# A change to a kernel

A Trainium2 kernel in raw Bass. Each change is traced through the code before it is run; then its result is given, and at the end why.

## The inputs

From the reference program:

~~~python
kernel_name = 'mk_sandwich_d2_jaxref_r8_494bf6'
~~~

The reference program's inputs, by name, type and shape:

~~~text
L0_attn_video: float32 [8, 512, 128]
L0_attn_Wq: float32 [128, 128]
L0_attn_bq: float32 [128]
L0_attn_Wk: float32 [128, 128]
L0_attn_bk: float32 [128]
L0_attn_Wv: float32 [128, 128]
L0_attn_bv: float32 [128]
L0_attn_Wo: float32 [128, 128]
L0_attn_bo: float32 [128]
L0_attn_proj: float32 [32, 8]
L0_attn_W1: float32 [512, 128]
L0_attn_b1: float32 [512]
L0_attn_W2: float32 [128, 512]
L0_attn_b2: float32 [128]
L0_attn_g2: float32 [128]
L0_attn_be2: float32 [128]
L0_attn_g3: float32 [128]
L0_attn_be3: float32 [128]
L0_ffn_in_proj_w: float32 [384, 128]
L0_ffn_in_proj_b: float32 [384]
L0_ffn_out_proj_w: float32 [128, 128]
L0_ffn_out_proj_b: float32 [128]
L0_ffn_gate_w: float32 [8, 128]
L0_ffn_gate_b: float32 [8]
L0_ffn_expert_w: float32 [8, 128, 128]
L0_ffn_expert_b: float32 [8, 128]
L0_ffn_ln1_w: float32 [128]
L0_ffn_ln1_b: float32 [128]
L0_ffn_ln2_w: float32 [128]
L0_ffn_ln2_b: float32 [128]
L1_attn_Wq: float32 [128, 128]
L1_attn_Wk: float32 [128, 128]
L1_attn_Wv: float32 [128, 128]
L1_attn_Wo: float32 [128, 128]
L1_attn_We: float32 [16, 128]
L1_ffn_gate_W: float32 [8, 128]
L1_ffn_w1_e: float32 [8, 128, 512]
L1_ffn_w3_e: float32 [8, 128, 512]
L1_ffn_w2_e: float32 [8, 512, 128]
L1_ffn_w1_s: float32 [8, 128, 64]
L1_ffn_w3_s: float32 [8, 128, 64]
L1_ffn_w2_s: float32 [8, 64, 128]
~~~

## The kernel

This version passes the check below. Parts that the changes do not touch are left out, as marked.

~~~python
from contextlib import ExitStack
import concourse.bass as bass
from concourse import mybir
F32 = mybir.dt.float32
F32R = mybir.dt.float32r
BF16 = mybir.dt.bfloat16
I32, U32 = mybir.dt.int32, mybir.dt.uint32
ALU = mybir.AluOpType
ACT = mybir.ActivationFunctionType
AXX = mybir.AxisListType.X
RMAX = bass.bass_isa.ReduceOp.max
B, S, D = 8, 512, 128
P = 128
T = S // P
# ... lines 15 to 18 left out
NE = 8
# ... lines 20 to 74 left out
def clear(nc, sems):
    with nc.Block() as block:
        @block.gpsimd
        def _(pool):
# ... lines 79 to 84 left out
def performer_layer(nc, X, ident, w, consts, padded):
    ctx = ExitStack()
    with ctx:
# ... lines 88 to 118 left out
        y_ready, yb_ready, yT_ps, yT_ready = sem("y_ready"), sem("yb_ready"), sem("yT_ps"), sem("yT_ready")
# ... lines 120 to 159 left out
        def _(sp):
            late = slice(LANES * T, B * T)
            sp.dma_start(X[:, late, :], consts["video"].rearrange("b (t p) d -> p (b t) d", p=P)[:, late, :]).then_inc(x_loaded, 16)
# ... lines 163 to 172 left out
        def _(pe):
# ... lines 174 to 203 left out
            def project(f):
                if f == 0:
                    pe.wait_ge(first_loaded, 16 * len(first_loads))
                pe.wait_ge(yT_ready, f + 1)
# ... lines 208 to 326 left out
        def _(pool):
# ... lines 328 to 391 left out
        def _(dve):
# ... lines 393 to 398 left out
            def moments(k, c):
                ch.sync()
                for t in range(T):
                    last = nc.vector.bn_aggr(mv[k][:, c, t, :], stats[k][:, t, :])
                ch.do(last)
                ch.sync()
                nc.vector.tensor_scalar_add(mv[k][:, c, :, 1], mv[k][:, c, :, 1], EPS).then_inc(var_ready[k], 1)
            def offsets(k, c):
                dve.wait_ge(rstd_ready[k], c + 1)
                nc.vector.scalar_tensor_tensor(nb[k][:, c], mv[k][:, c, :, 0], -1.0, rstd[k][:, c], ALU.mult, ALU.mult).then_inc(nb_ready[k], 1)
# ... lines 409 to 524 left out
        def _(act):
            def normalise(k, c, dst, src, signal):
                act.wait_ge(nb_ready[k], c + 1)
                for t in range(T):
                    last = nc.scalar.activation(dst[:, t, :], src[:, t, :], ACT.Identity, scale=rstd[k][:, c, t:t + 1], bias=nb[k][:, c, t:t + 1])
                last.then_inc(signal, 1)
# ... lines 531 to 535 left out
            def keep_input(f):
# ... lines 537 to 539 left out
                nc.scalar.activation(yT[:], bank("yT", f)[:], ACT.Copy).then_inc(yT_ready, 1)
            def keep_projected(f):
# ... lines 542 to 552 left out
                nc.scalar.activation(v[f % 2][:], by_token(bank("v", f)), ACT.Copy).then_inc(v_ready, 1)
            def keep_lengths(f):
# ... lines 555 to 557 left out
                nc.scalar.activation(dgT[:], bank("dg", f)[0:64, :], ACT.Copy, scale=0.5 * DH ** -0.5).then_inc(dgT_ready, 1)
            def place_lengths(f):
# ... lines 560 to 563 left out
                nc.scalar.activation(dg[f % 2][:], bank("dgt", f)[:, 0:T * 64].rearrange("p (t k) -> p t k", t=T), ACT.Copy).then_inc(dg_ready, 1)
# ... lines 565 to 579 left out
            def keep_contexts(m):
                act.wait_ge(cx_ps, m + 1)
                nc.scalar.activation(cx[:], bank("cx", m)[:, 0:2 * P].rearrange("p (k m) -> p k m", k=2), ACT.Copy).then_inc(cx_ready, 1)
            def keep_x1(e):
# ... lines 584 to 586 left out
                nc.scalar.activation(x1T[:], bank("x1T", e)[:], ACT.Copy).then_inc(x1T_ready, 1)
# ... lines 588 to 627 left out
def attention_layer(nc, X, Y, ident, w, consts, causal):
# ... lines 629 to 650 left out
    with ctx:
# ... lines 652 to 676 left out
        cut, cutT = sb("cut", [P, 2, GH * T], F32R), sb("cutT", [P, 32], F32R)
# ... lines 678 to 685 left out
        if causal:
            bq, bk, bv = sb("bq", [P, 1]), sb("bk", [P, 1]), sb("bv", [P, D])
            cos, sin = sb("cos", [P, T, D]), sb("sin", [P, T, D])
            bo, gain, shift = sb("bo", [P, D]), sb("gain", [P, D]), sb("shift", [P, D])
# ... lines 690 to 709 left out
        yT_ps, yT_ready, rT_ps, rT_ready = sem("yT_ps"), sem("yT_ready"), sem("rT_ps"), sem("rT_ready")
# ... lines 711 to 738 left out
        def _(sp):
# ... lines 740 to 745 left out
            def copies(dst, rows):
                for k, part in ((0, 0), (2, 1), (4, 2)):
                    sp.dma_start(dst[k:k + 2].rearrange("k p s -> p k s"), rows[:, part:part + 2].bitcast(F32)).then_inc(stored, 16)
# ... lines 749 to 799 left out
        def _(pool):
# ... lines 801 to 810 left out
            def turn(c, k):
                if c == 0 and k == 0:
                    pool.wait_ge(loaded, 16 * len(loads))
                if k == 0:
                    pool.wait_ge(y_ready, c + 1)
                    if c:
                        pool.wait_ge(rot_ready, c)
                    pair = lambda ap: ap.rearrange("p t (k two) -> p (t k) two", two=2)
                    for m in range(2):
                        last = nc.gpsimd.tensor_tensor(pair(turned[:])[:, :, m], pair(tokens(c))[:, :, 1 - m], pair(sin[:])[:, :, m], ALU.mult)
                    last.then_inc(turned_ready, 1)
                if c < 2:
                    return
                if k == 1:
                    pool.wait_ge(rT_ps, c)
                    ch.do(nc.gpsimd.tensor_tensor(rot[:], tokens(c), cos[:], ALU.mult))
                if k == 2:
                    pool.wait_ge(turned_ready, c + 1)
                    ch.sync()
                    nc.gpsimd.tensor_tensor(rot[:], rot[:], turned[:], ALU.add).then_inc(rot_ready, 1)
# ... lines 831 to 848 left out
            def finish(a, k):
                if k == 0:
                    pool.wait_ge(z_ready, a + 1)
                if causal:
                    if k == 0:
                        ch.do(nc.gpsimd.tensor_tensor(z[:], z[:], bc(gain[:], T), ALU.mult))
                    else:
                        ch.sync()
                        nc.gpsimd.tensor_tensor(Y[:, a * T:(a + 1) * T, :], z[:], bc(shift[:], T), ALU.add).then_inc(done, 1)
# ... lines 858 to 921 left out
        def _(dve):
            ch = Chain(dve, dve_steps, 0, None)
            ch.start(0)
            def moments(c, k):
                if k == 0:
                    for t in range(T):
                        last = nc.vector.bn_stats(stats[:, t, :], X[:, c * T + t, :])
                    ch.do(last)
                if k == 1:
                    ch.sync()
                    for t in range(T):
                        last = nc.vector.bn_aggr(mv[:, c, t, :], stats[:, t, :])
                    ch.do(last)
                if k == 2:
                    ch.sync()
                    nc.vector.tensor_scalar_add(mv[:, c, :, 1], mv[:, c, :, 1], EPS).then_inc(var_ready, 1)
            def offsets(c):
                dve.wait_ge(rstd_ready, c + 1)
                nc.vector.scalar_tensor_tensor(nb[:, c], mv[:, c, :, 0], -1.0, rstd[:, c], ALU.mult, ALU.mult).then_inc(nb_ready, 1)
# ... lines 941 to 1025 left out
            if causal:
                dve.wait_ge(masks_loaded, 16)
                nc.vector.tensor_copy(maskb[:], maskf[:])
                nc.vector.tensor_copy(identb[:], ident[:]).then_inc(masks_ready, 1)
            for b in rounds:
                c, a = b + 2, b - 1
                for h in range(STEPS):
# ... lines 1033 to 1042 left out
                    if within(c):
# ... lines 1044 to 1047 left out
                        if c >= 2 and h == OFFSETS:
                            offsets(c)
# ... lines 1050 to 1059 left out
        def _(act):
            def normalise(c):
                act.wait_ge(nb_ready, c + 1)
                if c and not causal:
                    act.wait_ge(yT_ps, c)
                for t in range(T):
                    last = nc.scalar.activation(tokens(c)[:, t, :], X[:, c * T + t, :], ACT.Identity, scale=rstd[:, c, t:t + 1],
                                                bias=nb[:, c, t:t + 1])
                last.then_inc(y_ready, 1)
            def keep_turned(c):
                act.wait_ge(yT_ps, c + 1)
                nc.scalar.activation(yT[:], bank("yT", c)[:], ACT.Copy).then_inc(yT_ready, 1)
            def keep_rotated(c):
                act.wait_ge(rT_ps, c + 1)
                nc.scalar.activation(rT[:], bank("rT", c)[:], ACT.Copy).then_inc(rT_ready, 1)
            def keep_projected(c, k):
# ... lines 1076 to 1081 left out
                else:
                    last = nc.scalar.activation(qk[:, k], src[:], ACT.Copy, scale=1.0 if k else SCALE)
                last.then_inc(qk_kept, 1)
            def keep_context(c):
# ... lines 1086 to 1088 left out
                for k, scale in ((0, 0.1), (1, 1.0)):
                    nc.scalar.activation(cc[:, k], bank("c", c)[0:CE, :], ACT.Copy, scale=scale).then_inc(c_kept, 1)
            def keep_values(c):
# ... lines 1092 to 1094 left out
                nc.scalar.activation(V[:, c % VR * T:(c % VR + 1) * T, :], by_token(bank("v", c)), ACT.Copy).then_inc(v_ready, 1)
# ... lines 1096 to 1101 left out
            def keep_out(b, hf):
# ... lines 1103 to 1105 left out
                nc.scalar.activation(oe[:, hf], o_bank[:], ACT.Copy).then_inc(kept, 1)
            def keep_heads(a, hf):
# ... lines 1108 to 1110 left out
                nc.scalar.activation(ot[:, hf], bank(f"o{hf}", a)[:], ACT.Copy).then_inc(ot_ready, 1)
            def keep_attended(a):
                act.wait_ge(oT_ps, a + 1)
                nc.scalar.activation(oT[:], bank("oT", a)[:], ACT.Copy).then_inc(oT_ready, 1)
            def keep_output(a):
                act.wait_ge(wo_ps, a + 1)
                nc.scalar.activation(r[:], by_token(bank("wo", a)), ACT.Copy).then_inc(r_ready, 1)
# ... lines 1118 to 1124 left out
            for b in rounds:
                c, a = b + 2, b - 1
                for h in range(STEPS):
# ... lines 1128 to 1131 left out
                    if within(c):
                        if h == NORM:
                            normalise(c)
# ... lines 1135 to 1161 left out
        def _(pe):
            pe.wait_ge(loaded, 16 * len(loads))
            def vacated(name, b, k=0):
# ... lines 1165 to 1171 left out
                if before == "yT":
                    pe.wait_ge(yT_ready, b + 1)
# ... lines 1174 to 1187 left out
            def turn_tokens(c):
                pe.wait_ge(y_ready, c + 1)
                vacated("yT", c)
                for t in range(T):
                    last = nc.tensor.transpose(tile(bank("yT", c), t), tokens(c)[:, t, :], ident[:])
                last.then_inc(yT_ps, 1)
            def turn_rotated(c):
                pe.wait_ge(rot_ready, c + 1)
                vacated("rT", c)
                for t in range(T):
                    last = nc.tensor.transpose(tile(bank("rT", c), t), rot[:, t, :], ident[:])
                last.then_inc(rT_ps, 1)
            def project(c, k):
                if causal:
                    pe.wait_ge(rT_ready, c + 1)
                else:
                    pe.wait_ge(yT_ready, c + 1)
# ... lines 1205 to 1207 left out
            def project_values(c):
                pe.wait_ge(yT_ready, c + 1)
# ... lines 1210 to 1216 left out
            def turn_out(a, hf):
                pe.wait_ge(kept, a * 2 + hf + 1)
                vacated(f"o{hf}", a)
                for t in range(T):
                    last = nc.tensor.transpose(tile(bank(f"o{hf}", a), t), oe[:, hf, t * P:(t + 1) * P], ident[:])
                last.then_inc(o_ps, 1)
            def turn_back(a):
                pe.wait_ge(o_used, a * 2 + 2)
                vacated("oT", a)
                for t in range(T):
                    last = nc.tensor.transpose(tile(bank("oT", a), t), o[:, t, :], ident[:])
# ... lines 1228 to 1236 left out
            def score(b, g, j, t):
                n = (g * GH + j) * T + t
                if causal and b == n == 0:
                    pe.wait_ge(masks_ready, 1)
                if j == 0 and t == 0:
                    pe.wait_ge(stack[g], (b + 1) * NL * 16)
                vacated("s", b, n)
                keys = P * (t + 1) if causal else S
                out = bank("s", b, n)
                last = nc.tensor.matmul(out[:, 0:keys], qst[0:KS, g, j, t * P:(t + 1) * P], kst[0:KS, g, j, 0:keys],
                                        start=True, stop=not causal)
                if causal:
                    last = nc.tensor.matmul(out[:, keys - P:keys], identb[:], maskb[:], start=False, stop=True)
                last.then_inc(s_ready, 1)
            def scores_by_key(b, g, j, u):
# ... lines 1252 to 1256 left out
                elif u == 0:
# ... lines 1258 to 1279 left out
            for b in rounds:
                c, a = b + 2, b - 1
                for h in range(STEPS):
                    g, j, u = h // 8, h // 2 % GH, h % 2
                    ahead, behind = group(b, g + 2), group(b, g - 1)
                    if within(ahead[0]):
                        score(*ahead, j, 2 * u)
                    if within(b):
                        scores_by_key(b, g, j, u)
                    if within(ahead[0]):
                        score(*ahead, j, 2 * u + 1)
# ... lines 1291 to 1345 left out
def gate_tokens(nc, SRC, ident, w, consts, GATES, prefix, experts=None, halves=None, values=None):
    ctx = ExitStack()
    with ctx:
# ... lines 1349 to 1358 left out
        small = [ctx.enter_context(nc.psum_tensor(f"{prefix}small{L}", [P, 512], F32)) for L in lanes]
# ... lines 1360 to 1380 left out
        lg_ready, e_ready, gates_ready = sem("lg_ready"), sem("e_ready"), sem("gates_ready")
# ... lines 1382 to 1386 left out
        def _(sp):
# ... lines 1388 to 1397 left out
        def _(pool):
# ... lines 1399 to 1406 left out
        def _(act):
            with act.Fori(0, IT) as i:
                for L in lanes:
                    to = bass.ds((i * WIDE + L) * S, S)
                    act.wait_ge(yT_ps[L], i + 1)
                    nc.scalar.activation(yf[L][:], y_bank[L][:], ACT.Copy).then_inc(yf_ready[L], 1)
                    kept = halves[0][:, to] if halves else values[:, to]
                    nc.scalar.activation(kept, y_bank[L][:], ACT.Copy).then_inc(yT_kept[L], 1)
            if halves:
                for e in range(FIRST):
                    act.wait_ge(staged[e], 48)
                    nc.scalar.activation(high[:, e], stage[e][:], ACT.Copy).then_inc(high_ready, 1)
            else:
                act.wait_ge(lg_ready, 1)
                nc.scalar.activation(lg[:], lg[:], ACT.Exp).then_inc(e_ready, 1)
                with act.Fori(0, IT) as i:
                    for L in lanes:
                        act.wait_ge(gT_ps[L], i + 1)
                        nc.scalar.activation(gT[L][:], small[L][0:NE, :], ACT.Copy).then_inc(gT_ready[L], 1)
        @block.vector
        def _(dve):
            ch = Chain(dve, dve_steps, PER, passed)
            with dve.Fori(0, IT) as i:
# ... lines 1430 to 1451 left out
                for L in lanes:
                    dve.wait_ge(gate_ps[L], i + 1)
                    logits = small[L][:, 0:T * NE].rearrange("p (t e) -> p t e", e=NE)
                    if halves:
                        ch.do(nc.vector.tensor_copy(GATES[:, tiles[L], 0:NE], logits))
                    else:
                        ch.do(nc.vector.tensor_tensor(lg[:, tiles[L], :], logits, bc(gb[:], T), ALU.add))
# ... lines 1459 to 1464 left out
            else:
                ch.start(0, IT * PER)
                ch.sync()
                shift_logits(nc, ch, lg, red).then_inc(lg_ready, 1)
# ... lines 1469 to 1482 left out
        def _(pe):
            with pe.Fori(0, IT) as i:
                for L in lanes:
                    pe.wait_ge(y_ready[L], i + 1)
                    for t in range(T):
                        last = nc.tensor.transpose(y_bank[L][:, t * P:(t + 1) * P], y[L][:, t, :], ident[:])
# ... lines 1489 to 1498 left out
            if not halves:
                pe.wait_ge(lg_ready, 1)
                with pe.Fori(0, IT) as i:
                    for L in lanes:
                        pe.wait_ge(gl_ready[L], i + 1)
                        for t in range(T):
                            last = nc.tensor.transpose(small[L][0:NE, t * P:(t + 1) * P], gl[L][:, t, :], ident[:])
# ... lines 1506 to 1514 left out
def mixture_weights(nc, ctx, w, consts):
    sb = lambda name, shape: ctx.enter_context(nc.sbuf_tensor("mo_" + name, shape, F32))
    loaded = ctx.enter_context(nc.semaphore("mo_loaded"))
    we, gw, gb, order, gain, shift = sb("we", [P, NE * D]), sb("gw", [P, NE]), sb("gb", [P, NE]), sb("order", [P, NE]), sb("gain", [P, D]), sb("shift", [P, D])
    loads = [(we, w["expertT"]), (gw, w["gateT"]), (gb, w["gate_b"]), (order, consts["order"]), (gain, w["ln2_w"]), (shift, w["ln2_b"])]
    with nc.Block() as block:
        @block.sync
        def _(sp):
            for dst, src in loads:
                sp.dma_start(dst[:], src).then_inc(loaded, 16)
    return we, gw, gb, order, gain, shift, loaded, len(loads)
def mixture_layer(nc, X, Y, ident, weights, w, consts):
    DX = 5
# ... lines 1528 to 1535 left out
    we, gw, gb, order, gain, shift, mix_loaded, n_loads = weights
    ctx = ExitStack()
    with ctx:
# ... lines 1539 to 1570 left out
        def _(sp):
            sp.dma_start(eb[:], w["expert_b"]).then_inc(eb_loaded, 16)
        @block.tensor
        def _(pe):
            def turn(c):
                if c >= 2:
                    pe.wait_ge(xT_ready, c)
                for t in range(T):
                    last = nc.tensor.transpose(tile(turned(c), t), Y[:, c * T + t, :], ident[:])
                last.then_inc(xT_ps, 1)
            def logits(c):
# ... lines 1582 to 1605 left out
            turn(0)
            turn(1)
            logits(0)
            logits(1)
            for b in range(B):
                ahead = b % GB == 0 and b + GB < B
                for t in range(T):
                    experts(b, t)
                    if ahead and t == 0:
                        turn(b + 2)
                    if ahead and t == 1:
                        logits(b + 2)
                        turn(b + 3)
                    if ahead and t == 2:
                        logits(b + 3)
        @block.gpsimd
        def _(pool):
# ... lines 1623 to 1643 left out
            def affine(a):
# ... lines 1645 to 1647 left out
                nc.gpsimd.tensor_tensor(n1[a % 2][:], n1[a % 2][:], bc(shift[:], T), ALU.add).then_inc(y_ready, 1)
# ... lines 1649 to 1660 left out
        def _(dve):
# ... lines 1662 to 1675 left out
            def gate(G, i):
                tiles = slice(G * GT, (G + 1) * GT)
                l, p = lg[:, tiles, :], tmp[:, tiles, :]
                top, low = red[:, tiles, 0], red[:, tiles, 1]
                if i not in (1, 4):
                    dve.wait_ge(dve_steps, gate_step[G])
                if i == 1:
                    dve.wait_ge(lp_ready, (G + 1) * GB)
# ... lines 1684 to 1688 left out
                if i == 4:
                    dve.wait_ge(exp_ready, G + 1)
# ... lines 1691 to 1713 left out
                gate_step[G] = ch.n
# ... lines 1715 to 1734 left out
            def moments(a, k):
                if k == 0:
                    dve.wait_ge(z_ready, a + 1)
                    for t in range(T):
                        last = nc.vector.bn_stats(stats[:, t, :], z[a % 2][:, t, :])
                    ch.do(last)
                if k == 1:
                    ch.sync()
                    for t in range(T):
                        last = nc.vector.bn_aggr(mv[:, a, t, :], stats[:, t, :])
                    ch.do(last)
                if k == 2:
                    ch.sync()
                    nc.vector.tensor_scalar_add(mv[:, a, :, 1], mv[:, a, :, 1], EPS).then_inc(var_ready, 1)
            def offsets(a):
                dve.wait_ge(rstd_ready, a + 1)
                nc.vector.scalar_tensor_tensor(nb[:, a], mv[:, a, :, 0], -1.0, rstd[:, a], ALU.mult, ALU.mult).then_inc(nb_ready, 1)
# ... lines 1752 to 1768 left out
            def residual(a):
                dve.wait_ge(n2_ready, a + 1)
                x = X[:, a * T:(a + 1) * T, :]
# ... lines 1772 to 1776 left out
            for b in rounds:
                for s in range(SLOTS):
# ... lines 1779 to 1787 left out
                    if within(b - 1):
                        for i, slot in enumerate((STATS, AGGR, EPS_SLOT)):
                            if s == slot:
                                moments(b - 1, i)
                        if s == OFFSETS:
                            offsets(b - 1)
# ... lines 1794 to 1803 left out
        def _(act):
            def keep_turned(c):
                act.wait_ge(xT_ps, c + 1)
                nc.scalar.activation(xT[:, c], turned(c), ACT.Copy).then_inc(xT_ready, 1)
            def exponentials(G):
                tiles = slice(G * GT, (G + 1) * GT)
                act.wait_ge(shifted, G + 1)
                nc.scalar.activation(lg[:, tiles, :], lg[:, tiles, :], ACT.Exp).then_inc(exp_ready, 1)
            def weigh(b, t):
# ... lines 1813 to 1818 left out
                for k in range(AX):
                    e = DX + k
                    last = nc.scalar.activation(aw[b % 2][:, k, t, :], pb[n % BANKS][:, e * D:(e + 1) * D], ACT.Copy,
                                                scale=gates[:, n, e:e + 1])
                last.then_inc(weighted, 1)
            def normalise(a):
                act.wait_ge(nb_ready, a + 1)
                if a >= 2:
                    act.wait_ge(n2_ready, a - 1)
                for t in range(T):
                    last = nc.scalar.activation(n1[a % 2][:, t, :], z[a % 2][:, t, :], ACT.Identity, scale=rstd[:, a, t:t + 1],
                                                bias=nb[:, a, t:t + 1])
                last.then_inc(n1_ready, 1)
# ... lines 1832 to 1842 left out
            for b in rounds:
                ahead = b % GB == 0 and b + GB < B
                for t in range(T):
# ... lines 1846 to 1849 left out
                    if within(b - 2) and t == 0:
                        normalise(b - 2)
# ... lines 1852 to 1855 left out
def routed_layer(nc, X, ident, w, consts, out, padded):
    FRONT = 8
    NT, SEG, NONE = 23, B * S, 1 << 20
    G, GN = 2, B * T // 2
    DX = D + 2
# ... lines 1861 to 1866 left out
    routed_before = lambda i: sum(1 for k, _ in TILES[:i] if k == "routed")
    M = N * FC
    ctx = ExitStack()
    with ctx:
# ... lines 1871 to 1873 left out
            return sems[-1]
        sb = lambda name, shape, dt=F32: ctx.enter_context(nc.sbuf_tensor("sw_" + name, shape, dt))
        ps = lambda name: ctx.enter_context(nc.psum_tensor("sw_" + name, [P, 512], F32))
# ... lines 1877 to 1884 stand in the diff
        YT, rows = sb("YT", [P, B * S]), sb("rows", [P, B * T, 2, DX])
        lg, tmp = sb("lg", [P, B * T, NE]), sb("tmp", [P, B * T, NE])
        hot, red = sb("hot", [P, 2, B * T, NE]), sb("red", [P, B * T, 2])
        mask, cbs = ([sb(f"{n}{g}", [P, P], BF16) for g in range(G)] for n in ("mask", "cbs"))
        rank, picked, slots = sb("rank", [P, GN, NE]), sb("picked", [P, B * T, 2]), sb("slots", [P, B * T, 2], U32)
# ... lines 1890 to 1901 left out
        chosen = [rows[:, b * T:(b + 1) * T, :, 0:D] for b in range(B)]
# ... lines 1903 to 1907 left out
        flip_ps, yT_ready, logit_ps = sem("flip_ps"), sem("yT_ready"), sem("logit_ps")
        lg_ready, e_ready, mask_ready, gate_ready = sem("lg_ready"), sem("e_ready"), sem("mask_ready"), sem("gate_ready")
        cb_ps, cb_ready, rank_ps, slots_ready, where_ready = (sem(n) for n in ("cb_ps", "cb_ready", "rank_ps", "slots_ready", "where_ready"))
# ... lines 1911 to 1913 left out
        g_ps, u_ps, silu_ready, hf_ready, hh_ready, hl_ready, d_used = (sem(n) for n in ("g_ps", "u_ps", "silu_ready", "hf_ready", "hh_ready", "hl_ready", "d_used"))
# ... lines 1915 to 1919 left out
        levels, tri, number, offset = marks[:, 0:NE], marks[:, NE:NE + 64], marks[:, NE + 64:NE + 64 + NT], marks[:, NE + 64 + NT:]
        nines = lambda ap: ap.rearrange("p (a e) -> p a e", e=NE)
        tile = lambda bank, t: bank[:, t * P:(t + 1) * P]
# ... lines 1923 to 1929 stand in the diff
        def _(sp):
            def load_weights(s, expert):
                if s >= 2:
                    sp.wait_ge(wl_ready, s - 1)
                sp.dma_start(raw[s % 2][:], w["all"][expert]).then_inc(w_loaded[s % 2], 16)
            def store(b):
                sp.wait_ge(done, b + 1)
                sp.dma_start(out[b].rearrange("(t p) d -> p t d", p=P), X[:, b * T:(b + 1) * T, :]).then_inc(out_stored, 16)
# ... lines 1938 to 1962 left out
                store(b)
            sp.wait_ge(out_stored, B * 16)
        @block.tensor
# ... lines 1966 to 1978 stand in the diff
                    last = nc.tensor.matmul(place, YT[:, n * P:(n + 1) * P], gw[:], start=True, stop=True)
                last.then_inc(logit_ps, 1)
            def ranks(g):
# ... lines 1982 to 1985 left out
                nc.tensor.matmul(t_in[:, g * 256:g * 256 + P], mask[g][:], ones[:], start=True, stop=True)
                place = t_in[:, g * 256 + P:g * 256 + 2 * P]
# ... lines 1988 to 1992 left out
                if g == G - 1:
                    for k in range(G):
                        last = nc.tensor.matmul(t_in[:, 0:NE], cbs[k][:], same[:, 0:NE], start=k == 0, stop=k == G - 1)
# ... lines 1996 to 1998 left out
            def up(m):
# ... lines 2000 to 2005 left out
                if m >= 2:
                    pe.wait_ge(silu_ready, m - 1)
                    pe.wait_ge(hf_ready, m - 1)
                tokens = (xh[i % 2][:], xl[i % 2][:])
                mm3(nc, g_bank[m % 2][:], both(uses[i], 0, c), tokens).then_inc(g_ps, 1)
                mm3(nc, u_bank[m % 2][:], both(uses[i], 1, c), tokens).then_inc(u_ps, 1)
            def down(m):
# ... lines 2013 to 2021 stand in the diff
            def turn_in(i):
                j = TILES[i][1]
# ... lines 2024 to 2028 left out
                for t in range(T):
                    last = nc.tensor.transpose(tile(t_in, t), xin[j % XR][:, t, 0:D], ident[:])
                last.then_inc(in_ps, 1)
            def turn_out(i):
# ... lines 2033 to 2057 stand in the diff
                    turn_out(i - 2)
                if i + 1 < N and is_routed(i + 1) and c == turning(i + 1):
                    turn_in(i + 1)
            turn_out(N - 1)
        @block.scalar
        def _(act):
            def normalise(b):
                act.wait_ge(nb_ready, b + 1)
                for t in range(T):
                    last = nc.scalar.activation(rows[:, b * T + t, 0, 0:D], X[:, b * T + t, :], ACT.Identity, scale=rstd[:, b, t:t + 1],
                                                bias=nb[:, b, t:t + 1])
# ... lines 2069 to 2075 stand in the diff
                    act.wait_ge(d_used, FC * (last_use[s - WR] + 1))
                nc.scalar.activation(wh[s % WR][:], raw[s % 2][:], ACT.Copy).then_inc(wh_ready, 1)
            def exponent(g):
                act.wait_ge(lg_ready, g + 1)
                part = lg[:, g * GN:(g + 1) * GN, :]
                nc.scalar.activation(part, part, ACT.Exp).then_inc(e_ready, 1)
            def token_high(i):
                kind, n = TILES[i]
                if i >= 2:
                    act.wait_ge(u_ps, FC * (i - 1))
                if kind == "routed":
                    act.wait_ge(in_ps, routed_before(i) + 1)
                    nc.scalar.activation(xh[i % 2][:], t_in[:], ACT.Copy).then_inc(xh_ready, 1)
                else:
                    act.wait_ge(yT_ready, n + 1)
                    nc.scalar.activation(xh[i % 2][:], YT[:, n * S:(n + 1) * S], ACT.Copy).then_inc(xh_ready, 1)
            def gated(m):
                act.wait_ge(g_ps, m + 1)
                if m >= 2:
                    act.wait_ge(hf_ready, m - 1)
                nc.scalar.activation(silu[m % 2][:], g_bank[m % 2][:], ACT.Silu).then_inc(silu_ready, 1)
            def high_half(m):
                act.wait_ge(hf_ready, m + 1)
                if m >= RING:
                    act.wait_ge(d_used, m - RING + 1)
                nc.scalar.activation(hh[m % RING][:], hf[m % 3][:], ACT.Copy).then_inc(hh_ready, 1)
            def finish(i):
                kind, n = TILES[i]
                act.wait_ge(out_ps, i + 1)
                if kind == "shared":
                    nc.scalar.activation(shared[:, n * T:(n + 1) * T, :], bank_tiles(t_out), ACT.Copy, scale=0.5 / NE).then_inc(yo_ready, 1)
# ... lines 2107 to 2109 left out
                for t in range(T):
                    last = nc.scalar.activation(yo[n % YR][:, t, :], tile(t_out, t), ACT.Copy, scale=xin[n % XR][:, t, D:D + 1])
                last.then_inc(yo_ready, 1)
            def settle(b):
                act.wait_ge(nb_ready, B + b + 1)
                for t in range(T):
                    last = nc.scalar.activation(chosen[b][:, t, 1, :], chosen[b][:, t, 0, :], ACT.Identity,
                                                scale=rstd[:, B + b, t:t + 1], bias=nb[:, B + b, t:t + 1])
# ... lines 2118 to 2138 stand in the diff
                    token_high(i + 1)
                if c == 0 and i + 1 < N and uses[i + 1] != uses[i]:
                    cut_high(uses[i + 1])
# ... lines 2142 to 2147 left out
        def _(pool):
# ... lines 2149 to 2154 left out
            def copy(b):
                pool.wait_ge(y_ready, b + 1)
                nc.gpsimd.tensor_copy(rows[:, b * T:(b + 1) * T, 1, 0:D], rows[:, b * T:(b + 1) * T, 0, 0:D]).then_inc(copied, 1)
            def cut_low(s):
                pool.wait_ge(wh_ready, s + 1)
                nc.gpsimd.tensor_tensor(wl[s % WR][:], raw[s % 2][:], wh[s % WR][:].bitcast(F32), ALU.subtract).then_inc(wl_ready, 1)
            def scatter(g):
                pool.wait_ge(slots_ready, g + 1)
# ... lines 2163 to 2169 stand in the diff
            def send(i):
                j = TILES[i][1]
                pool.wait_ge(yo_ready, i + 1)
# ... lines 2173 to 2180 left out
                                        ).then_inc(halfway, 1)
            rsqrt(0)
            for b in range(B):
# ... lines 2184 to 2190 stand in the diff
            for g in range(G):
                scatter(g)
            for i in range(FRONT - 1, N):
# ... lines 2194 to 2206 left out
        def _(dve):
            ch = Chain(dve, dve_steps, 0, passed)
            ch.start(0)
            def moments(n, src):
                for t in range(T):
                    last = nc.vector.bn_stats(stats[:, n % 2, t, :], src[:, t, :])
                ch.do(last)
                ch.sync()
                for t in range(T):
                    last = nc.vector.bn_aggr(mv[:, n, t, :], stats[:, n % 2, t, :])
                ch.do(last)
                ch.sync()
                nc.vector.tensor_scalar_add(mv[:, n, :, 1], mv[:, n, :, 1], EPS).then_inc(var_ready, 1)
            def offsets(n):
                dve.wait_ge(rstd_ready, n + 1)
                nc.vector.scalar_tensor_tensor(nb[:, n], mv[:, n, :, 0], -1.0, rstd[:, n], ALU.mult, ALU.mult).then_inc(nb_ready, 1)
            def gate(g):
                part = slice(g * GN, (g + 1) * GN)
# ... lines 2225 to 2233 left out
                for k, (src, one) in enumerate(((probs, first), (left, second))):
# ... lines 2235 to 2237 left out
                    nc.vector.tensor_scalar_mul(rows[:, part, k, D], best[:, :, 0], 0.5).then_inc(gate_ready, 1)
                    yield ch.sync()
                    ch.do(nc.vector.tensor_tensor(one, one, bc(order[:], GN), ALU.mult))
# ... lines 2241 to 2247 left out
                        yield ch.sync()
                nc.vector.tensor_tensor(mask[g][:].rearrange("p (n e) -> p n e", e=NE), first, second, ALU.add).then_inc(mask_ready, 1)
                yield
# ... lines 2251 to 2257 stand in the diff
            def place(g):
                part = slice(g * GN, (g + 1) * GN)
                dve.wait_ge(cb_ps, g + 1)
                nc.vector.tensor_copy(cbs[g][:], t_in[:, g * 256:g * 256 + P]).then_inc(cb_ready, 1)
                dve.wait_ge(rank_ps, g + 1)
                ranked = t_in[:, g * 256 + P:g * 256 + 2 * P].rearrange("p (n e) -> p n e", e=NE)
                ch.do(nc.vector.tensor_tensor(rank[:], ranked, bc(offset, GN), ALU.add))
# ... lines 2265 to 2270 left out
                nc.vector.tensor_copy(slots[:, part, :], picked[:, part, :]).then_inc(slots_ready, 1)
            def plan():
                dve.wait_ge(rank_ps, G)
                ch.do(nc.vector.tensor_copy(tot[:], t_in[:, 0:NE]))
# ... lines 2275 to 2298 left out
            def product(m):
# ... lines 2300 to 2304 left out
                nc.vector.tensor_tensor(hf[m % 3][:], silu[m % 2][:], u_bank[m % 2][:], ALU.mult).then_inc(hf_ready, 1)
# ... lines 2306 to 2310 left out
            def token_low(i):
                kind, n = TILES[i]
                dve.wait_ge(xh_ready, i + 1)
                if i >= 2:
                    dve.wait_ge(u_ps, FC * (i - 1))
                src = t_in[:] if kind == "routed" else YT[:, n * S:(n + 1) * S]
                nc.vector.tensor_tensor(xl[i % 2][:], src, xh[i % 2][:].bitcast(F32), ALU.subtract).then_inc(xl_ready, 1)
            def fetch(i):
# ... lines 2319 to 2321 left out
                nc.vector.tensor_copy(dT[i % 2][:], d_bank[i % 2][:]).then_inc(dT_ready, 1)
# ... lines 2323 to 2325 left out
                nc.vector.tensor_tensor(pair[:, :, 0, :], pair[:, :, 0, :], pair[:, :, 1, :], ALU.add).then_inc(added, 1)
                dve.wait_ge(added, b + 1)
            def residual(b):
# ... lines 2329 to 2338 stand in the diff
                    nc.vector.tensor_copy(rows[:, :, :, D + 1].bitcast(U32), ids[:]).then_inc(ids_ready, 1)
                if b == 1:
# ... lines 2341 to 2365 stand in the diff
                    plan()
                if i + 1 < N and c == min(turning(i + 1) + 1, FC - 1):
                    token_low(i + 1)
# ... lines 2369 to 2373 left out
            moments(B, chosen[0][:, :, 0, :])
            for b in range(B):
                if b + 1 < B:
                    second_sum(b + 1)
                    moments(B + b + 1, chosen[b + 1][:, :, 0, :])
                offsets(B + b)
# ... lines 2380 to 2382 left out
def build(nc, dram, out):
    ctx = ExitStack()
    with ctx:
        X = ctx.enter_context(nc.sbuf_tensor("X", [P, B * T, D], F32))
        ident = ctx.enter_context(nc.sbuf_tensor("ident", [P, P], F32))
# ... lines 2388 to 2391 left out
        with nc.Block() as block:
            @block.sync
            def _(sp):
                sp.dma_start(ident[:], dram["ident"]).then_inc(x_loaded, 16)
                sp.dma_start(X[:, first, :], x_dram[:, first, :]).then_inc(x_loaded, 16)
                sp.wait_ge(x_loaded, 32)
        w = lambda prefix: {k[len(prefix):]: v for k, v in dram.items() if k.startswith(prefix)}
        performer_layer(nc, X, ident, w("L0_attn_"), consts, padded)
        with nc.sbuf_tensor("Y", [P, B * T, D], F32) as Y, ExitStack() as held:
            weights = mixture_weights(nc, held, w("L0_ffn_"), dram)
            attention_layer(nc, X, Y, ident, w("L0_ffn_"), dram, True)
            mixture_layer(nc, X, Y, ident, weights, w("L0_ffn_"), dram)
        attention_layer(nc, X, None, ident, w("L1_attn_"), dram, False)
        routed_layer(nc, X, ident, w("L1_ffn_"), consts, out, padded)
def layouts(i):
# ... lines 2407 to 2409 left out
    rows = lambda a: con(np.broadcast_to(a.reshape(1, -1), (P, a.size)))
# ... lines 2411 to 2420 left out
    for n in ("bo", "b2", "g2", "be2", "g3", "be3"):
        d[p + n] = rows(i[p + n])
    p = "L0_ffn_"
    order = np.arange(D).reshape(H, DH).T.reshape(-1)
    for n, k in (("q", 0), ("k", 1), ("v", 2)):
        own = k * D + (np.arange(D) if n == "v" else order)
        d[p + "W" + n + "T"] = con(i[p + "in_proj_w"][own].T)
        d[p + "b" + n] = (rows if n == "v" else col)(i[p + "in_proj_b"][own])
# ... lines 2429 to 2433 left out
    for n in ("out_proj_b", "gate_b", "ln1_w", "ln1_b", "ln2_w", "ln2_b"):
        d[p + n] = rows(i[p + n])
# ... lines 2436 to 2445 left out
    d["ident"] = np.eye(P, dtype=f)
# ... lines 2447 to 2454 left out
    d["marks"] = rows(np.concatenate([k * S, (k[None] <= k[:, None]).reshape(-1), np.arange(23), k * B * S]).astype(f))
# ... lines 2456 to 2479 left out
~~~

## The check

Each version is built for the chip and then run in the instruction-level simulator with its race detector on. The run must end, and the outputs must be finite and agree with the reference within bounds. A version can fail by a data race, a semaphore race, a deadlock, NaN or inf, wrong values, a read of memory that it has not written, or a refusal by the build. The simulator fills memory that was never written with NaN and refuses most reads of bytes that still belong to an earlier tile.

## Change 1, to the kernel above

~~~diff
--- before.py
+++ after.py
@@ -1877,8 +1877,9 @@
         xs, ys = consts["xs"], nc.dram_tensor("sw_ys", [2 * B * S, D], F32, kind="Internal").ap()
         g_bank, u_bank, d_bank = ([ps(f"{n}{k}") for k in range(2)] for n in "gud")
         t_in, t_out = ps("t_in"), ps("t_out")
-        flips = g_bank + u_bank
-        logits = d_bank
+        EARLY = B // G
+        flips = g_bank + u_bank + [t_out] * EARLY
+        logits = [d_bank[0][:, 0:GN * NE], t_in[:, 256:256 + GN * NE]]
         gw, order, tables, marks = sb("gw", [P, NE]), sb("order", [P, NE]), sb("tables", [P, 3, P]), sb("marks", [P, NE + 64 + NT + NE])
         upper, before, same, ones = (sb(n, [P, P], BF16) for n in ("upper", "before", "same", "ones"))
         ids, half = sb("ids", [P, B * T, 2]), sb("half", [P, T])
@@ -1923,7 +1924,8 @@
         bank_tiles = lambda bank: bank[:].rearrange("p (t d) -> p t d", t=T)
         is_routed = lambda i: TILES[i][0] == "routed"
         turning = lambda i: FC - 1 if TILES[i] == ("routed", 0) else 1
-        LATER, PER_STEP = 8, 2
+        RANKS, SHIFT, LATER, PER_STEP = 1, 7, 13, 2
+        pace = lambda n: RANKS + 3 + 13 * n // 16
         ctx.callback(clear, nc, sems)
         block = ctx.enter_context(nc.Block())
         @block.sync
@@ -1966,13 +1968,15 @@
         def _(pe):
             def turn(b):
                 pe.wait_ge(y_ready, b + 1)
-                if b >= 4:
-                    pe.wait_ge(yT_ready, b - 3)
-                for t in range(T):
-                    last = nc.tensor.transpose(tile(flips[b % 4], t), rows[:, b * T + t, 0, 0:D], ident[:])
+                if b > EARLY:
+                    pe.wait_ge(yT_ready, b)
+                for t in range(T):
+                    last = nc.tensor.transpose(tile(flips[b], t), rows[:, b * T + t, 0, 0:D], ident[:])
                 last.then_inc(flip_ps, 1)
             def score(b):
                 pe.wait_ge(yT_ready, b + 1)
+                if b == EARLY:
+                    pe.wait_ge(slots_ready, 1)
                 for t in range(T):
                     n = b * T + t
                     place = logits[n // GN][:, n % GN * NE:(n % GN + 1) * NE]
@@ -2013,9 +2017,9 @@
                 i, c = m // FC, m % FC
                 pe.wait_ge(hl_ready, m + 1)
                 if c == 0:
-                    if i < 2:
-                        pe.wait_ge(lg_ready, i + 1)
-                    else:
+                    if i == 0:
+                        pe.wait_ge(lg_ready, 1)
+                    elif i >= 2:
                         pe.wait_ge(dT_ready, i - 1)
                 mm3(nc, d_bank[i % 2][:], both(uses[i], 2, c), (hh[m % RING][:], hl[m % RING][:]), start=c == 0, stop=c == FC - 1
                     ).then_inc(d_used, 1)
@@ -2033,25 +2037,32 @@
                 pe.wait_ge(dT_ready, i + 1)
                 if i >= 1:
                     pe.wait_ge(yo_ready, i)
+                else:
+                    pe.wait_ge(yT_ready, B)
                 for t in range(T):
                     last = nc.tensor.transpose(tile(t_out, t), tile(dT[i % 2], t), ident[:])
                 last.then_inc(out_ps, 1)
             turn(0)
             turn(1)
             pe.wait_ge(first_loaded, 16 * len(first_loads))
-            for b in range(B):
-                if b + 2 < B:
+            for b in range(EARLY):
+                if b + 2 < EARLY:
                     turn(b + 2)
                 score(b)
-            pe.wait_ge(yT_ready, B)
             for m in range(M + LAG):
                 i, c = m // FC, m % FC
                 if m < M:
                     up(m)
                 if m >= LAG:
                     down(m - LAG)
-                if m == 1:
+                if m == 0:
+                    turn(EARLY)
+                if m == RANKS:
                     ranks(0)
+                if 2 <= m < 2 + EARLY - 1:
+                    turn(EARLY + m - 1)
+                if 3 <= m < 3 + EARLY:
+                    score(EARLY + m - 3)
                 if m == LATER:
                     ranks(1)
                 if c == 0 and i >= 2:
@@ -2069,7 +2080,7 @@
                 last.then_inc(y_ready, 1)
             def keep(b):
                 act.wait_ge(flip_ps, b + 1)
-                nc.scalar.activation(YT[:, b * S:(b + 1) * S], flips[b % 4][:], ACT.Copy).then_inc(yT_ready, 1)
+                nc.scalar.activation(YT[:, b * S:(b + 1) * S], flips[b][:], ACT.Copy).then_inc(yT_ready, 1)
             def cut_high(s):
                 act.wait_ge(w_loaded[s % 2], 16 * (s // 2 + 1))
                 if s >= WR:
@@ -2118,21 +2129,25 @@
                 last.then_inc(z_ready, 1)
             normalise(0)
             normalise(1)
-            for b in range(B):
+            for b in range(EARLY):
                 keep(b)
-                if b + 2 < B:
-                    normalise(b + 2)
-                if b == 3:
+                if b == 0:
+                    token_high(0)
+                normalise(b + 2)
+                if b == 1:
                     cut_high(0)
-                if b == 6:
-                    exponent(0)
-            exponent(1)
-            token_high(0)
+            exponent(0)
             for m in range(M):
                 i, c = m // FC, m % FC
                 gated(m)
                 if m >= 1:
                     high_half(m - 1)
+                if 0 <= m - 1 < EARLY:
+                    keep(EARLY + m - 1)
+                if m < EARLY - 2:
+                    normalise(EARLY + 2 + m)
+                if m == SHIFT:
+                    exponent(1)
                 if c == 1 and i >= 2:
                     finish(i - 2)
                 if i + 1 < N and c == min(turning(i + 1) + 1, FC - 1):
@@ -2163,7 +2178,7 @@
                 pool.wait_ge(copied, (g + 1) * B // G)
                 pool.wait_ge(gate_ready, 2 * (g + 1))
                 for n in range(g * GN, (g + 1) * GN):
-                    pool.wait_ge(hf_ready, n + 1)
+                    pool.wait_ge(hf_ready, pace(n))
                     for k in range(2):
                         nc.gpsimd.indirect_dma_start(xs[:, :], bass.IndirectOffsetOnAxis(ap=slots[:, n, k:k + 1], axis=0),
                                                      rows[:, n, k, :], None).then_inc(scattered, 16)
@@ -2184,7 +2199,7 @@
                 if b + 1 < B:
                     rsqrt(b + 1)
                 copy(b)
-                if b == 4:
+                if b == 3:
                     cut_low(0)
             pool.wait_ge(padded, 16 * PADS)
             pool.wait_ge(ids_ready, 1)
@@ -2251,7 +2266,7 @@
             def shift(g):
                 part = slice(g * GN, (g + 1) * GN)
                 dve.wait_ge(logit_ps, (g + 1) * B // G)
-                raw_logits = logits[g][:, 0:GN * NE].rearrange("p (n e) -> p n e", e=NE)
+                raw_logits = logits[g].rearrange("p (n e) -> p n e", e=NE)
                 ch.do(nc.vector.tensor_reduce(red[:, part, 0], raw_logits, AXX, ALU.max))
                 ch.sync()
                 nc.vector.tensor_tensor(lg[:, part, :], raw_logits, each(red[:, part, 0], NE), ALU.subtract).then_inc(lg_ready, 1)
@@ -2329,10 +2344,11 @@
                 dve.wait_ge(z_ready, b + 1)
                 x = X[:, b * T:(b + 1) * T, :]
                 nc.vector.tensor_tensor(x, x, chosen[b][:, :, 1, :], ALU.add).then_inc(done, 1)
-            moments(0, X[:, 0:T, :])
-            for b in range(B):
-                if b + 1 < B:
-                    moments(b + 1, X[:, (b + 1) * T:(b + 2) * T, :])
+            def input_moments(b):
+                moments(b, X[:, b * T:(b + 1) * T, :])
+            input_moments(0)
+            for b in range(EARLY + 1):
+                input_moments(b + 1)
                 offsets(b)
                 if b == 0:
                     dve.wait_ge(ids_loaded, 16)
@@ -2341,25 +2357,30 @@
                     dve.wait_ge(tables_loaded, 16 * len(table_loads))
                     for k, dst in enumerate((upper, before, same)):
                         nc.vector.tensor_copy(dst[:], tables[:, k, :]).then_inc(tables_ready, 1)
-                if b == 5:
-                    shift(0)
+                if b == 2:
+                    token_low(0)
+            shift(0)
             dve.wait_ge(first_loaded, 16 * len(first_loads))
             for _ in gate(0):
                 pass
-            shift(1)
-            token_low(0)
             later = gate(1)
             for m in range(M):
                 i, c = m // FC, m % FC
                 product(m)
-                for _ in range(PER_STEP):
+                for _ in range(PER_STEP if m > SHIFT else 0):
                     next(later, None)
                 if m >= 1:
                     low_half(m - 1)
-                for _ in range(PER_STEP):
+                for _ in range(PER_STEP if m > SHIFT else 0):
                     next(later, None)
-                if m == 1:
+                if m < EARLY - 1:
+                    if EARLY + 2 + m < B:
+                        input_moments(EARLY + 2 + m)
+                    offsets(EARLY + 1 + m)
+                if m == RANKS:
                     place(0)
+                if m == SHIFT:
+                    shift(1)
                 if m == LATER:
                     assert next(later, "none left") == "none left"
                     place(1)
~~~

### Trace

1. The hunks, in order:
   - 1877: `EARLY = B // G` = 4. `flips` becomes g0, g1, u0, u1 and then `t_out` four times. `logits` becomes `d_bank[0]` columns 0 to 127 and `t_in` columns 256 to 383.
   - 1923: `RANKS, SHIFT, LATER, PER_STEP = 1, 7, 13, 2`, and a `pace` function.
   - 1966: `turn` waits on `yT_ready` only for b > 4. `score(4)` waits on `slots_ready`.
   - 2013: `down` at i = 1 loses its `lg_ready` wait.
   - 2033: `turn_out(0)` gains a `yT_ready` wait. PE handles batches 0 to 3 before the m loop and 4 to 7 inside it.
   - 2069 and 2118: ACT `keep` uses `flips[b]`. Its prologue is cut to four batches, and the rest moves into the m loop.
   - 2163 and 2184: Pool scatter pacing changes, and `cut_low(0)` moves to b = 3.
   - 2251: `shift` reads the new logits views.
   - 2329 and 2341: the DVE prologue is cut. Later moments, offsets and `shift(1)` move into the m loop.

2. `flips` and the removed `pe.wait_ge(yT_ready, B)`. Does `up(0)` overwrite g0 or u0 before ACT has kept them? `turn(0..3)` fill g0, g1, u0, u1. The PE prologue ends with `score(3)`, whose `pe.wait_ge(yT_ready, b + 1)` is 4, so all four banks have been read by then. Closed.

3. `t_out` as flip target for batches 4 to 7. `turn(4)` has no `yT_ready` wait, but it is the first use of that bank. `turn(5)` waits `yT_ready` 5, set by `keep(4)`; `turn(7)` waits 7. `turn_out(0)` now waits `yT_ready` 8. One bank with one owner at a time; closed by `if b > EARLY: pe.wait_ge(yT_ready, b)` and the new else branch.

4. Logits views. Both are 16 * 8 = 128 fp32 columns. `logits[0]` is columns 0 to 127 of d0; `down` at i = 0 waits `lg_ready` 1, which `shift(0)` raises on its last read. The second bank d1 holds no logits any more, so i = 1 needs no such wait. `logits[1]` is `t_in` 256 to 383, while `ranks(0)` wrote `t_in` 0 to 255. Could `score(4)` write the bank while DVE reads ranks in `place(0)`? `score(4)` waits `slots_ready` 1, raised by the last step of `place(0)`. The start flag of a score clears the written bits over the bank but not the data, as the Trainium skill's PSUM page states, and `ranks(0)` has ended its groups on the same queue. Closed.

5. Early tokens. `token_high(0)` follows `keep(0)` on ACT and, if tile 0 is shared batch 0, waits `yT_ready` 1. The TILES list is left out, but `YT[:, n * S:(n + 1) * S]` is guarded by `yT_ready, n + 1`. `token_low(0)` on DVE at b = 2 waits `xh_ready` 1. It does not need any later DVE work: `keep(0)` needs `flip_ps` 1, from `turn(0)`, which needs `y_ready` 1, from `normalise(0)`. Closed.

6. The ACT prologue by hand:
   - Before the loop: `normalise(0)`, `normalise(1)`.
   - b = 0: `keep(0)`, `token_high(0)`, `normalise(2)`.
   - b = 1: `keep(1)`, `normalise(3)`, `cut_high(0)`.
   - b = 2: `keep(2)`, `normalise(4)`.
   - b = 3: `keep(3)`, `normalise(5)`.
   - Then `exponent(0)`, and m = 0 begins with `gated(0)`.

   `normalise(b)` opens with `act.wait_ge(nb_ready, b + 1)`, so `normalise(5)` needs `nb_ready` = 6.

7. The DVE prologue by hand. `input_moments(0)` comes first. Then `for b in range(EARLY + 1)` gives b = 0 to 4, each with `input_moments(b + 1)` and `offsets(b)`. Moments 0 to 5 are done, but offsets only 0 to 4. Each `offsets` increments `nb_ready` once, so the prologue leaves it at 5. `shift(0)` needs `logit_ps` 4. That is reachable, because `keep(3)` stands before `normalise(5)` and `score(3)` needs only `yT_ready` 4. `gate(0)` then runs; its use of exponentials depends on `exponent(0)`, whose `e_ready` ACT would raise only after `normalise(5)`. The wait line in `gate` is left out, so that dependency is not used here alone.

8. Where is the sixth increment? `offsets(EARLY + 1 + m)` at m = 0 is `offsets(5)`. It sits after `product(0)` in the DVE body. `product(0)` reads `silu[0]`, produced by `gated(0)` through `.then_inc(silu_ready, 1)`. The waits of `product` are in left-out lines, but its operand is written by `gated(0)` alone, so an ordered read has to follow it. `gated(0)` is behind `normalise(5)` on the ACT queue, which is strict FIFO by the Trainium skill's architecture and PSUM pages.

9. Is there another source of `nb_ready`? The only printed increment is in `offsets(n)`. The ones for n = B + b stand in the tail, after the m loop. The DVE hunk is printed from `input_moments(0)` through the m loop with the b == 0 and b == 1 bodies, and none calls `offsets(5)` earlier. Pool does not break the cycle either: `rsqrt(5)` can raise `rstd_ready` 6 from `var_ready` 6, but only DVE turns that into `nb_ready`. The cycle is ACT `normalise(5)` -> DVE `offsets(5)` -> DVE `product(0)` -> ACT `gated(0)` -> ACT `normalise(5)`. Probably `gate(0)` closes it even earlier through `exponent(0)`.

10. Remaining places. ACT's in-loop `normalise(6)` at m = 0 and `normalise(7)` at m = 1 need `nb_ready` 7 and 8, from DVE m = 1 and m = 2. `normalise(6)` follows `gated(0)` and `normalise(7)` follows `gated(1)`. DVE m = 1 begins with `product(1)`, which needs `gated(1)`, behind `normalise(6)`, which needs `offsets(6)` after `product(1)`. The same one-step lag recurs there. Pool: `cut_low(0)` at b = 3 needs `wh_ready` 1 from `cut_high(0)`, issued before the stall; closed. `pace(31)` = 1 + 3 + 25 = 29, below the earlier 32; closed.

11. Weighing. Banks, flips and logits are ordered by the printed waits. The offsets schedule is one batch short of what ACT asks for before it starts the gating work, whatever the timing. No printed access races before that point. The forecast is that ACT stops at `normalise(5)` with `nb_ready` at 5, DVE stops at `gate(0)` or `product(0)`, and PE and Pool follow.

Verdict before the run: it deadlocks (chance of passing: 3 in 100).

### Result

The version deadlocked.

~~~text
DeadlockException: Deadlock detected!
simulate(): machine quiescent with 34 timeline(s) still parked — deadlock:
  core 0 I-17664: parked on SemWait { wait: SyncWait { sync_type: semaphore, id: 210, ant_name: Some("sw_where_ready"), wait_mode: sem_ge_imm, wait_value: Some(1), wait_reg: None }, receive_overhead_ns: 0 }
  core 0 I-18452: parked on SemWait { wait: SyncWait { sync_type: semaphore, id: 216, ant_name: Some("sw_mask_ready"), wait_mode: sem_ge_imm, wait_value: Some(1), wait_reg: None }, receive_overhead_ns: 12 }
  core 0 I-20490: parked on SemWait { wait: SyncWait { sync_type: semaphore, id: 224, ant_name: Some("sw_nb_ready"), wait_mode: sem_ge_imm, wait_value: Some(6), wait_reg: None }, receive_overhead_ns: 8 }
[cut]
~~~

## Trying a fix

Steps 6 to 9 found this fault. `sw_nb_ready` 6 is ACT's `normalise(5)`. `sw_mask_ready` 1, owed by `gate(0)`, confirms DVE stopping there, likely on `exponent(0)`. `sw_where_ready` is likely downstream; the rest is cut. `normalise(5)` must follow `gated(0)`, matching DVE's printed `offsets(5)`; `normalise(6)` and `normalise(7)` likewise.

~~~diff
--- before.py
+++ after.py
@@ -2134,5 +2134,6 @@
                 if b == 0:
                     token_high(0)
-                normalise(b + 2)
+                if b + 2 <= EARLY:
+                    normalise(b + 2)
                 if b == 1:
                     cut_high(0)
@@ -2145,6 +2146,6 @@
                 if 0 <= m - 1 < EARLY:
                     keep(EARLY + m - 1)
-                if m < EARLY - 2:
-                    normalise(EARLY + 2 + m)
+                if m < EARLY - 1:
+                    normalise(EARLY + 1 + m)
                 if m == SHIFT:
                     exponent(1)
~~~

ACT's prologue now ends at batch 4, whose offsets DVE's prologue supplies. Batches 5, 6 and 7 follow `gated(0)`, `gated(1)` and `gated(2)`, paired with DVE's `offsets` at the same m. `turn(5)` to `turn(7)` at m = 2 to 4 come late enough, and every batch is normalised once. No space is added. The remaining risk is a second fault behind left-out waits or in the shared `t_in` and `t_out` banks. Chance of passing: 87 in 100.

The patched version passed the check.

The pass confirms that moving batches 5 to 7 behind `gated(0)` to `gated(2)` cures the hang; the patched version was not run on a chip. "`normalise(5)` must follow `gated(0)`" holds only while DVE keeps its order: `offsets(5)` in DVE's prologue is another place to mend. `exponent(0)` as the blocker was a guess at the left-out wait in `gate`. The patch gives up `normalise(5)` ahead of the gating work.

## Why change 1 failed

A queue that runs in order cannot reach an increment that stands behind work needing the waiter's own later output. The Trainium skill's PSUM page makes the ScalarE and VectorE queues strict FIFO. The printed lines put `offsets(5)` behind `gate(0)` and `product(0)` on VectorE, and `exponent(0)` and `gated(0)` behind `normalise(5)` on ScalarE. The waits inside `gate` and `product` stand in left-out lines and are inferred. Before the change all eight `offsets` stood ahead of `gate(0)` and all eight `normalise` ahead of `gated(0)`. A chip would hang too, since no increment can arrive.

The trace in hindsight. The forecast was right; steps 6 to 9 decided it.

Step 8 credits "strict FIFO by the Trainium skill's architecture and PSUM pages". The PSUM page states it; the architecture page gives each engine its own instruction stream.

Step 10's second cycle, `normalise(6)` at m = 0 against `offsets(6)` at DVE m = 1, recounts correctly. The patched version lacks it, as `normalise(6)` moves to m = 1, behind `gated(1)`.

Step 11 left "`gate(0)` or `product(0)`" open; the parked wait for the mask fits `gate(0)`, whose last step raises it. Step 7 named the unseen `gate` wait and did not rely on it. Step 5 depended on the left-out `TILES`, and step 9's `rsqrt(5)` on left-out Pool lines.

To carry over. When per-batch work is moved from a prologue into a main loop on two engines, compare the last semaphore value that the consumer's prologue waits for with the count that the producer's prologue gives. Then check each in-loop trip against what the producer itself needs first.
